# A change to a kernel

A Trainium2 kernel in raw Bass. Each change is traced through the code before it is run; then its result is given, and at the end why.

## The inputs

From the reference program:

~~~python
kernel_name = 'mk_conv_seq_d4_conv_nhwc768_r4_a6371a'
~~~

The reference program's inputs, by name, type and shape:

~~~text
x: float32 [4, 16, 16, 192]
L0_conv_norm1_g: float32 [192]
L0_conv_norm1_b: float32 [192]
L0_conv_qkv_w: float32 [192, 576]
L0_conv_qkv_b: float32 [576]
L0_conv_proj_w: float32 [192, 192]
L0_conv_proj_b: float32 [192]
L0_conv_rel_pos_h: float32 [27, 16]
L0_conv_rel_pos_w: float32 [27, 16]
L0_conv_norm2_g: float32 [192]
L0_conv_norm2_b: float32 [192]
L0_conv_mlp_w1: float32 [192, 768]
L0_conv_mlp_b1: float32 [768]
L0_conv_mlp_w2: float32 [768, 192]
L0_conv_mlp_b2: float32 [192]
L1_conv_wq: float32 [192, 576]
L1_conv_bq: float32 [576]
L1_conv_wk: float32 [192, 576]
L1_conv_bk: float32 [576]
L1_conv_wv: float32 [192, 576]
L1_conv_bv: float32 [576]
L1_conv_rel_pos_0: float32 [31, 48]
L1_conv_rel_pos_1: float32 [31, 48]
L1_conv_wo: float32 [576, 192]
L1_conv_bo: float32 [192]
L1_conv_ln1_scale: float32 [192]
L1_conv_ln1_offset: float32 [192]
L1_conv_ln2_scale: float32 [192]
L1_conv_ln2_offset: float32 [192]
L1_conv_w1: float32 [192, 768]
L1_conv_b1: float32 [768]
L1_conv_w2: float32 [768, 192]
L1_conv_b2: float32 [192]
L2_conv_g1: float32 [192]
L2_conv_beta1: float32 [192]
L2_conv_w_qkv: float32 [192, 576]
L2_conv_b_qkv: float32 [576]
L2_conv_w_proj: float32 [192, 192]
L2_conv_b_proj: float32 [192]
L2_conv_rel_pos_h: float32 [27, 16]
L2_conv_rel_pos_w: float32 [27, 16]
L2_conv_g2: float32 [192]
L2_conv_beta2: float32 [192]
L2_conv_w_fc1: float32 [192, 768]
L2_conv_b_fc1: float32 [768]
L2_conv_w_fc2: float32 [768, 192]
L2_conv_b_fc2: float32 [192]
L3_conv_w1: float32 [2, 8, 24, 24]
L3_conv_b1: float32 [2, 8, 24]
L3_conv_w2: float32 [2, 8, 24, 24]
L3_conv_b2: float32 [2, 8, 24]
~~~

## The kernel

This version passes the check below. Parts that the changes do not touch are left out, as marked.

~~~python
from contextlib import ExitStack
import numpy as np
import concourse.bass as bass
from concourse import mybir
F32 = mybir.dt.float32
F32R = mybir.dt.float32r
ALU = mybir.AluOpType
ACT = mybir.ActivationFunctionType
AX = mybir.AxisListType
NB, IMG, C = 4, 16, 192
TOK = IMG * IMG
NT = NB * TOK
TILES = NT // 128
CK = C // 2
HEADS, HALF = 12, 6
FF = 4 * C
FM = FF // 128
BIG = 2.0 ** 100
EDGE = 14
INNER = EDGE * EDGE
HALF_IN = INNER // 2
RIGHT = IMG * (IMG - EDGE)
BORDER = IMG * IMG - INNER
EDGES = 2 * BORDER
FIRST_EDGE = NB * INNER
PAD_KEYS = INNER - (IMG - EDGE) ** 2
FIRST_PAD = FIRST_EDGE + EDGES
PROBS = 2 * FIRST_EDGE + 2 * EDGES + 4 * EDGES
WINDOWS = 6
FREQ = IMG // 2 + 1
MODES = IMG * FREQ
MT = MODES // 2
NBLK, BS = 8, C // 8
SHRINK = 0.01
class Layer:
    def __init__(self, index, head_dim, window, eps, gelu):
        self.index, self.hd, self.win, self.eps, self.gelu = index, head_dim, window, eps, gelu
        self.pads = IMG % window != 0
        self.dim = HEADS * head_dim
        self.scale = head_dim ** -0.5
        self.per_chunk = CK // head_dim
        self.chunks = HEADS // self.per_chunk
        self.slot = 32 if head_dim == 16 else 64
        self.vcol = 32 if head_dim == 16 else 49
        self.per_group = 128 // self.slot
        self.groups = HEADS // self.per_group
        self.rel = 2 * window - 1
        self.npad = PAD_KEYS if self.pads else 0
        self.keys = NT + self.npad
        self.pc = self.npad // 2
        self.vtiles = 2 * NB + 2 if self.pads else TILES
        self.tiles = 1 if head_dim == 16 else 2
        self.ring = 6 if head_dim == 16 else 4
        parts = 2 if self.tiles == 1 else 1
        self.rel_row = 3 * head_dim if self.tiles == 1 else head_dim
        self.mask_row = self.rel_row + 2 * parts * window
        self.max_row = self.mask_row + (WINDOWS + 2 if self.pads else 0)
        self.rows = self.max_row + 2
        self.depth = (self.rows,) if self.tiles == 1 else (2 * head_dim + 2 * window, self.rows)
        self.aug_dmas = 3 if self.tiles == 1 else 6
        self.score_banks, self.unit_banks = ((2, 3, 4), (5,)) if self.tiles == 1 else ((2, 3), (4, 5))
        self.units = 6 if self.pads else 4
        self.pv_heads = 4 if self.pads else 2
        self.pv_steps = 5 if self.pads else 4
        self.max_units = 6 if self.pads else 4
        self.max_rows = 120 if self.pads else 128
        self.max_cols = 20 if self.pads else 16
        self.max_dmas = 2 if self.pads else 1
        self.per_pair = 4 if self.tiles == 1 else 8
LAYERS = [Layer(0, 16, 14, 1e-5, ACT.Gelu), Layer(1, 48, 16, 1e-5, ACT.Gelu_apprx_tanh),
          Layer(2, 16, 14, 1e-6, ACT.Gelu)]
def border():
    right = [(y, x, 0 if y < EDGE else 2) for y in range(IMG) for x in range(EDGE, IMG)]
    return right + [(y, x, 1) for y in range(EDGE, IMG) for x in range(EDGE)]
def key_constants(L):
    w, parts = L.win, 2 if L.tiles == 1 else 1
    n = L.keys if L.pads else TOK
    hot = np.zeros((w, parts, 2, n), np.float32)
    masks = np.zeros((WINDOWS + 2 if L.pads else 0, n), np.float32)
    ones = np.ones((2, n), np.float32)
    def place(j, kh, kw):
        hot[w - 1 - kh, :, 0, j] = 1
        hot[w - 1 - kw, :, 1, j] = 1
    if not L.pads:
        for j in range(TOK):
            place(j, *divmod(j, IMG))
        hot = hot.transpose(2, 0, 1, 3)
        return np.ascontiguousarray(np.concatenate([hot.reshape(-1, n), masks, ones]))
    for j in range(FIRST_EDGE):
        place(j, *divmod(j % INNER, w))
    for b in range(NB):
        for i, (y, x, window) in enumerate(border()):
            j = edge_keys(b // 2).start + b % 2 * BORDER + i
            place(j, y % w, x % w)
            masks[b % 2 * 3 + window, j] = 1
    j = FIRST_PAD
    real = IMG - w
    for kh in range(w):
        for kw in range(w):
            if kh < real and kw < real:
                continue
            place(j, kh, kw)
            if kw < real:
                masks[WINDOWS, j] = 1
            elif kh < real:
                masks[WINDOWS + 1, j] = 1
            j += 1
    return np.ascontiguousarray(np.concatenate([hot.reshape(-1, n), masks, ones]))
def query_masks():
    m = np.zeros((WINDOWS + 2, NT), np.float32)
    for b in range(NB):
        for i, (_, _, window) in enumerate(border()):
            j = edge_queries(b // 2).start + b % 2 * BORDER + i
            m[:WINDOWS, j] = -BIG
            m[b % 2 * 3 + window, j] = 0
            m[WINDOWS, j] = -BIG if window == 0 else 0
            m[WINDOWS + 1, j] = -BIG if window == 1 else 0
    return m
def edge_queries(k):
    return slice(FIRST_EDGE + k * EDGES, FIRST_EDGE + (k + 1) * EDGES)
def edge_keys(k):
    at = FIRST_EDGE + k * (EDGES + PAD_KEYS)
    return slice(at, at + EDGES)
def inner_keys(b, part=None):
    if part is None:
        return slice(b * INNER, (b + 1) * INNER)
    return slice(b * INNER + part * HALF_IN, b * INNER + (part + 1) * HALF_IN)
def pad_keys_of(pc):
    half = PAD_KEYS // 2
    return slice(FIRST_PAD + pc * half, FIRST_PAD + (pc + 1) * half)
def fourier():
    pos = np.arange(IMG)
    h, w, kh, kw = np.meshgrid(pos, pos, pos, np.arange(FREQ), indexing="ij")
    ang = 2 * np.pi * ((h * kh + w * kw) % IMG) / IMG
    cos, sin = np.cos(ang).reshape(TOK, MODES) / IMG, np.sin(ang).reshape(TOK, MODES) / IMG
    weight = np.tile(np.where((np.arange(FREQ) == 0) | (np.arange(FREQ) == FREQ - 1), 1.0, 2.0), IMG)
    fwd = np.concatenate([cos, -sin], 1)
    inv = np.stack([(cos * weight).T, (-sin * weight).T])
    fwd = fwd.reshape(2, 128, 2 * MODES).transpose(1, 0, 2)
    inv = inv.reshape(2, 2, MT, TOK).transpose(2, 1, 0, 3)
    return np.ascontiguousarray(fwd, np.float32), np.ascontiguousarray(inv, np.float32)
class Count:
    def __init__(self, nc, ctx, name, per_layer, step=1):
        self.sem = ctx.enter_context(nc.semaphore(name))
        self.base = [sum(per_layer[:i]) for i in range(len(per_layer) + 1)]
        self.step = step
    def at(self, layer, i):
        return self.sem, self.step * (self.base[layer] + i + 1)
SLOTS = max(L.ring for L in LAYERS)
MAX_BANK, TR_BANK, O_BANK = (0, 1), 5, (6, 7)
def alternate(main, extra):
    taken = 0
    for i, step in enumerate(main):
        yield step, False
        while taken * len(main) < (i + 1) * len(extra):
            yield extra[taken], True
            taken += 1
def spread(main, extra):
    return [step for step, _ in alternate(main, extra)] if main else extra
def chunk_units(c):
    return [(kind, c, u) for kind in ("q", "k", "rh", "rw") for u in range(2)]
def first_chunk(L, heads):
    early = [("q", 0, 0)] if L.pads else [("q", 0, 0), ("k", 0, 0)]
    out = [(*unit, 4 + k) for k, unit in enumerate(early)]
    out.append(("turn", 0, 1, 2))
    for k, unit in enumerate(u for u in chunk_units(0) if u not in early):
        out.append((*unit, k % 4))
        if L.pads and unit == ("q", 0, 1):
            out.append(("split", 0, 0, 0))
    out += [("aug", h, 0, 0) for h in range(heads)]
    return out + [("v", t, 0, 4 + 2 * (t % 2)) for t in range(L.vtiles)]
# ... lines 172 to 222 left out
def whole_attention(L):
# ... lines 224 to 237 left out
    def lay_out_heads():
        while waiting and waiting[0] < ready and waiting[0] - L.ring < scored:
            out.append(("aug", waiting.pop(0), 0, 0))
    finished = []
# ... lines 242 to 252 left out
        for k, part in enumerate(finished):
# ... lines 254 to 274 left out
    out += finished
    assert not units and not waiting
    return out
def attention_steps(L):
# ... lines 279 to 297 left out
def all_steps():
    for L in LAYERS:
        for step, i, u, bank in attention_steps(L):
            if step in ("next_ln", "next_turn"):
                yield LAYERS[L.index + 1], step[5:], i, u, bank
            else:
                yield L, step, i, u, bank
def build(nc, io, out):
    with ExitStack() as ctx:
        _build(nc, ctx, io, out)
def _build(nc, ctx, io, out):
    def sb(where, name, shape, dt=F32):
        return where.enter_context(nc.sbuf_tensor(name, shape, dt))
    def count(name, per_layer, step=1):
        return Count(nc, ctx, name, per_layer, step)
    X = sb(ctx, "X", [128, TILES, C])
    XNOS = sb(ctx, "XNOS", [128, TILES * C])
    XN = XNOS[:, :].rearrange("p (t c) -> p t c", t=TILES)
    OS = XNOS[:, 0:NT].rearrange("p (k t) -> p k t", k=2)
    XT = sb(ctx, "XT", [CK, 2, NT])
    IDN = sb(ctx, "IDN", [128, 128])
    STAT = sb(ctx, "STAT", [128, TILES, 6])
    MV = sb(ctx, "MV", [128, TILES, 2])
    STD = sb(ctx, "STD", [128, TILES])
    RSTD = sb(ctx, "RSTD", [128, TILES])
    EPS = sb(ctx, "EPS", [128, 2])
    WQKV = sb(ctx, "WQKV", [CK, 2, 3 * max(L.dim for L in LAYERS)])
    COL = [sb(ctx, f"COL{L.index}", [128, 8 + 2 * L.chunks + FM]) for L in LAYERS]
    SKB = [sb(ctx, f"SKB{L.index}", [CK, L.chunks]) for L in LAYERS]
    VB = [sb(ctx, f"VB{L.index}", [128, L.dim]) for L in LAYERS]
    B2 = [sb(ctx, f"B2_{L.index}", [128, C]) for L in LAYERS]
    RB = [sb(ctx, f"RB{L.index}", [CK, 2, L.rel, L.per_chunk]) for L in LAYERS]
    PS = ctx.enter_context(nc.psum_tensor("PS", [128, 8, 512], F32))
    mem = []
    for L in LAYERS:
# ... lines 333 to 335 left out
        m["WP"] = sb(frame, f"WP{n}", [128, L.groups, C])
        attn = ExitStack()
        rw = L.per_chunk * L.win
        m["OT"] = sb(attn, f"OT{n}", [128, L.groups, NT])
        m["REL"] = sb(attn, f"REL{n}", [rw, 2, 2, NT] if L.tiles == 1 else [2 * rw, 2, NT], F32R)
        m["QHL"] = sb(attn, f"QHL{n}", [CK, 3 if L.pads else 2, NT], F32R)
        m["KHL"] = sb(attn, f"KHL{n}", [CK, 3 if L.pads else 2, L.keys], F32R)
        m["QA"] = sb(attn, f"QA{n}", [max(L.depth), L.tiles, L.ring, NT], F32R)
        m["KA"] = sb(attn, f"KA{n}", [max(L.depth), L.tiles, L.ring, L.keys], F32R)
        if L.pads:
            m["q"] = XNOS[0:CK, 0:NT]
            m["k"] = m["OT"][0:CK, :, :].rearrange("p g t -> p (g t)")[:, 0:L.keys]
            m["PT"] = sb(attn, f"PT{n}", [EDGES, 4, PROBS])
            m["XP"] = m["PT"][0:CK, 2:4, 0:NT]
            m["KC"], m["QM"] = m["PT"][0:L.rows - L.rel_row, 0, 0:L.keys], m["PT"][0:WINDOWS + 2, 1, 0:NT]
            m["BV"] = sb(attn, f"BV{n}", [L.pc, HEADS, L.slot])
        else:
            m["q"] = sb(attn, f"QD{n}", [CK, NT])[:, :]
            m["k"] = sb(attn, f"KD{n}", [CK, NT])[:, :]
            m["PT"] = sb(attn, f"PT{n}", [128, 2, 2, NT])
            m["KC"] = sb(attn, f"KC{n}", [L.rows - L.rel_row, TOK])[:, :]
        m["NM"] = sb(attn, f"NM{n}", [L.max_rows, 2, L.max_cols // 2])
        m["HL"] = sb(attn, f"HL{n}", [L.max_rows, 2, L.max_cols], F32R)
        m["NR"] = sb(attn, f"NR{n}", [L.max_cols, 2, L.max_rows], F32R)
        m["V"] = sb(attn, f"V{n}", [128, L.vtiles, HEADS * L.vcol + L.slot - L.vcol])
        m["SUMS"] = sb(attn, f"SUMS{n}", [128, 2, L.per_group * NT // 128])
        attn.close()
        m["HT"] = sb(frame, f"HT{n}", [128, FM, NT])
        m["W1"] = sb(frame, f"W1_{n}", [CK, 2, FF])
        m["W2"] = sb(frame, f"W2_{n}", [128, FM, C])
# ... lines 366 to 368 left out
    spectral.enter_context(nc.sbuf_tensor("under_mlp", [128, 11000], F32))
    FW = sb(spectral, "FW", [128, 2, 2 * MODES])
    GI = sb(spectral, "GI", [MT, 2, 2, TOK])
    WS = sb(spectral, "WS", [CK, 2, 2, 2, CK])
# ... lines 373 to 376 left out
    XF = sb(spectral, "XF", [CK, 2, 2, NB * MODES])
    O1 = sb(spectral, "O1", [CK, 2, 2, NB * MODES])
    O2 = sb(spectral, "O2", [MT, 2, NB, 2, 2, CK])
    SH = sb(spectral, "SH", [MT, 2, 2, 2 * C])
    Y = sb(spectral, "Y", [128, TILES, C])
    spectral.close()
    def per(f):
        return [f(L) for L in LAYERS] + [0]
    dve_step = ctx.enter_context(nc.semaphore("dve_step"))
    x_in = [count(f"x_in{half}", [1, 0, 0, 0], 16) for half in range(2)]
    first_in = count("first_in", [3, 0, 0, 0], 16)
    const_in = count("const_in", [4 * 3 - 1, 0, 0, 0], 16)
    wqkv_in = count("wqkv_in", [1, 1, 1, 0], 16)
    wp_in = count("wp_in", [1, 1, 1, 0], 16)
    mlp_in = count("mlp_in", [2, 2, 2, 0], 16)
    masks_in = count("masks_in", per(lambda L: 2 if L.pads else 1), 16)
    spectral_in = count("spectral_in", [0, 0, 0, 5], 16)
    const_rows = per(lambda L: L.ring * 2)
    aug_const = count("aug_const", const_rows, 16)
    xp_done = count("xp_done", per(lambda L: 2 if L.pads else 0))
    hl_zero = count("hl_zero", [1, 1, 1, 0])
    v_ones = count("v_ones", [1, 1, 1, 0])
    pad_values = count("pad_values", per(lambda L: 1 if L.pads else 0))
    pad_keys = count("pad_keys", per(lambda L: L.chunks if L.pads else 0))
    skb_done = count("skb_done", [1, 1, 1, 0])
    mean_var = count("mean_var", [4, 4, 4, 0])
    std_done = count("std_done", [4, 4, 4, 0])
    xn_done = count("xn_done", [2 * TILES] * 3 + [0])
    xt_psum = count("xt_psum", [8, 8, 8, 0])
    xt_done = count("xt_done", [8, 8, 8, 0])
    v_psum = count("v_psum", per(lambda L: L.vtiles))
    v_done = count("v_done", per(lambda L: L.vtiles))
    two = per(lambda L: 2 * L.chunks)
    psum_of = {kind: count(kind + "_psum", two) for kind in ("q", "k", "rh", "rw")}
    q_done, k_done = count("q_done", two), count("k_done", two)
    rh_done, rw_done = count("rh_done", two), count("rw_done", two)
    rh_hi_done, rw_hi_done = count("rh_hi_done", two), count("rw_hi_done", two)
    one = per(lambda L: L.chunks)
    q_hi, q_lo, k_hi, k_lo = (count(x, one) for x in ("q_hi", "q_lo", "k_hi", "k_lo"))
    aug_in = [count(f"aug_in{r}", per(lambda L: L.aug_dmas * len(range(r, HEADS, L.ring)) * (r < L.ring)), 16)
              for r in range(SLOTS)]
    max_psum = count("max_psum", per(lambda L: HEADS * L.max_units))
    max_done = count("max_done", per(lambda L: HEADS * L.max_units))
    max_hi, max_lo = count("max_hi", [HEADS] * 3 + [0]), count("max_lo", [HEADS] * 3 + [0])
# ... lines 421 to 448 left out
    def aug_at(L, h):
        return aug_in[h % L.ring].at(L.index, (h // L.ring + 1) * L.aug_dmas - 1)
    def max_row_at(L, h):
        return max_row_in[h % 2].at(L.index, (h // 2 + 1) * L.max_dmas - 1)
    def chunk_read(L, c):
        return [aug_at(L, h) for h in range(c * L.per_chunk, (c + 1) * L.per_chunk)]
    def inverses(L, g):
        return io["inverses"][g * L.per_group:(g + 1) * L.per_group, :]
    def values(L, t, h):
        return mem[L.index]["V"][0:v_rows(L, t), t, h * L.vcol:h * L.vcol + L.slot]
    def image(ap):
        return ap.rearrange("r (b y x) -> r b y x", b=NB, y=IMG)
    def by_window(ap, b=NB):
        first = b * INNER
        edges = ap[:, first:first + b * BORDER].rearrange("r (b e) -> r b e", b=b)
        return (ap[:, 0:first].rearrange("r (b y x) -> r b y x", b=b, y=EDGE),
                edges[:, :, 0:RIGHT].rearrange("r b (y x) -> r b y x", y=IMG),
                edges[:, :, RIGHT:].rearrange("r b (y x) -> r b y x", x=EDGE))
    def by_place(ap):
        return ap[:, :, 0:EDGE, 0:EDGE], ap[:, :, :, EDGE:], ap[:, :, EDGE:, 0:EDGE]
    def rel_views(L, m, step, u, bank, low):
        axis, rows = int(step == "rw"), L.per_chunk * L.win
        if L.tiles == 2:
            p = slice(axis * rows, (axis + 1) * rows)
            tile, part = image(m["REL"][p, low, :]), slice(8 * u, 8 * u + 8)
            if step == "rh":
                return [(tile[:, :, part, :], PS[p, bank, :].rearrange("r (y b x) -> r b y x", b=NB, y=8))]
            return [(tile[:, :, :, part], PS[p, bank, :].rearrange("r (x b y) -> r b y x", b=NB, x=8))]
        inner, right, bottom = by_window(m["REL"][:, low, axis, :])
        if step == "rh":
            src = PS[0:rows, bank, :].rearrange("r (y b x) -> r b y x", b=NB, y=8)
            if u == 0:
                return [(inner[:, :, 0:8, :], src[:, :, :, 0:EDGE]), (right[:, :, 0:8, :], src[:, :, :, EDGE:])]
            return [(inner[:, :, 8:, :], src[:, :, 0:EDGE - 8, 0:EDGE]), (right[:, :, 8:, :], src[:, :, :, EDGE:]),
                    (bottom, src[:, :, EDGE - 8:, 0:EDGE])]
        src = PS[0:rows, bank, :].rearrange("r (x b y) -> r b y x", b=NB, x=8)
        if u == 0:
            return [(inner[:, :, :, 0:8], src[:, :, 0:EDGE, :]), (bottom[:, :, :, 0:8], src[:, :, EDGE:, :])]
        return [(inner[:, :, :, 8:], src[:, :, 0:EDGE, 0:EDGE - 8]), (right, src[:, :, :, EDGE - 8:]),
                (bottom[:, :, :, 8:], src[:, :, EDGE:, 0:EDGE - 8])]
    def v_rows(L, t):
        return 128 if not L.pads else HALF_IN if t < 2 * NB else EDGES
    def raw(ap):
        return ap.bitcast(F32) if ap.dtype == F32R else ap
    block = ctx.enter_context(nc.Block())
    @block.sync
    def _(sp):
        for tiles in (slice(0, TILES // 2), slice(TILES // 2, TILES)):
            sp.dma_start(X[:, tiles, :], io["x"].rearrange("(t p) c -> p t c", p=128)[:, tiles, :])\
                .then_inc(x_in[tiles.start > 0].sem, 16)
        for dst, src in ((IDN[:, :], io["idn"]), (EPS[:, :], io["eps"]), (COL[0][:, :], io["col0"])):
            sp.dma_start(dst, src).then_inc(first_in.sem, 16)
        def load_wqkv(n):
            sp.dma_start(WQKV[:, :, 0:3 * LAYERS[n].dim], io[f"wqkv{n}"]).then_inc(wqkv_in.sem, 16)
        def load_constants(L):
            n, m = L.index, mem[L.index]
            rows = L.rows - L.rel_row
            sp.dma_start(m["KC"], io[f"kc{n}"]).then_inc(masks_in.sem, 16)
            if L.pads:
                sp.dma_start(m["QM"], io["qm"]).then_inc(masks_in.sem, 16)
            sp.wait_ge(*masks_in.at(n, 1 if L.pads else 0))
            for s in range(L.ring):
                if L.pads:
                    sp.dma_start(raw(m["KA"][L.rel_row:L.rows, 0, s, :]), m["KC"]).then_inc(aug_const.sem, 16)
                    sp.dma_start(raw(m["QA"][L.mask_row:L.max_row, 0, s, :]), m["QM"]).then_inc(aug_const.sem, 16)
                else:
                    for tile, row, size in ((1, L.rel_row, rows), (0, 2 * L.hd, 2 * L.win)):
                        kdst = raw(m["KA"][row:row + size, tile, s, :])
                        sp.dma_start(kdst.rearrange("r (b t) -> r b t", b=NB),
                                     m["KC"][0:size, :].unsqueeze(1).broadcast_to([size, NB, TOK]))\
                            .then_inc(aug_const.sem, 16)
        def load_proj(n):
            sp.dma_start(mem[n]["WP"][:, :, :], io[f"wp{n}"]).then_inc(wp_in.sem, 16)
        load_wqkv(0)
        for L in LAYERS:
            n = L.index
            for dst, src in ((RB[n][:, :, :, :], io[f"rb{n}"]), (VB[n][:, :], io[f"vb{n}"].partition_broadcast(128)),
                             (B2[n][:, :], io[f"b2_{n}"].partition_broadcast(128)),
                             (COL[n][:, :], io[f"col{n}"]))[:3 if n == 0 else 4]:
                sp.dma_start(dst, src).then_inc(const_in.sem, 16)
        load_proj(0)
        load_constants(LAYERS[0])
        for L, step, h, u, bank in all_steps():
            n, m = L.index, mem[L.index]
            if step == "aug":
                s, c, i = h % L.ring, h // L.per_chunk, h % L.per_chunk
                if h >= L.ring:
                    sp.wait_ge(*scores_psum.at(n, L.units * (h - L.ring + 1) - 1))
                hd, end = L.hd, L.tiles - 1
                mine = slice(i, None, L.per_chunk)
# ... lines 539 to 544 left out
                for dst, src in moves:
                    sp.dma_start(raw(dst), raw(src)).then_inc(aug_in[s].sem, 16)
                sp.wait_ge(*k_lo.at(n, c))
                if L.pads:
# ... lines 549 to 552 left out
                for dst, src in moves:
                    sp.dma_start(raw(dst), raw(src)).then_inc(aug_in[s].sem, 16)
                sp.wait_ge(*rh_done.at(n, 2 * c + 1))
                sp.wait_ge(*rw_done.at(n, 2 * c + 1))
# ... lines 557 to 562 left out
                for dst, src in moves:
                    sp.dma_start(raw(dst), raw(src)).then_inc(aug_in[s].sem, 16)
            elif step == "maxT":
                s, p = h % L.ring, h % 2
                row = m["QA"][L.max_row:L.rows, L.tiles - 1, s, :]
# ... lines 568 to 573 left out
                for dst, src in moves:
                    sp.dma_start(raw(dst), raw(src)).then_inc(max_row_in[p].sem, 16)
            elif step == "weights":
                for wait in chunk_read(L, L.chunks - 1):
# ... lines 578 to 599 left out
            elif step == "ln" and h == 1 and u == 1:
# ... lines 601 to 606 left out
                else:
                    load_constants(LAYERS[n + 1])
            elif step == "down" and h == TILES - 1 and n + 1 < len(LAYERS):
                sp.wait_ge(*x_end.at(n, TILES - 1))
                load_proj(n + 1)
        for half in range(2):
            t = TILES // 2
            sp.wait_ge(*y_done.at(3, (half + 1) * t - 1))
            sp.dma_start(out[half * t * 128:(half + 1) * t * 128, :].rearrange("(t p) c -> p t c", p=128),
                         Y[:, half * t:(half + 1) * t, :]).then_inc(y_out.sem, 16)
        sp.wait_ge(*y_out.at(3, 1))
    @block.gpsimd
    def _(pool):
        def prepare(L):
            n, m = L.index, mem[L.index]
            if n:
                pool.wait_ge(*x_mid.at(n - 1, TILES - 1))
            nc.gpsimd.memset(m["HL"][:, :, :].bitcast(F32), 0.0).then_inc(hl_zero.sem, 1)
            v = m["V"][:, :, 0:HEADS * L.vcol].rearrange("p t (h d) -> p t h d", h=HEADS)
            for t in range(L.vtiles):
                if L.vcol > L.hd + 1:
                    nc.gpsimd.memset(v[:, t, :, L.hd + 1:], 0.0)
                if L.slot > L.vcol:
                    nc.gpsimd.memset(m["V"][:, t, HEADS * L.vcol:], 0.0)
                ins = nc.gpsimd.memset(v[:, t, :, L.hd:L.hd + 1], 1.0)
            ins.then_inc(v_ones.sem, 1)
            if L.pads:
                pool.wait_ge(*const_in.at(0, 10))
                nc.gpsimd.memset(m["BV"][:, :, L.hd + 1:], 0.0)
                nc.gpsimd.memset(m["BV"][:, :, L.hd:L.hd + 1], 1.0)
                nc.gpsimd.tensor_copy(m["BV"][:, :, 0:L.hd],
                                      VB[n][0:L.pc, :].rearrange("p (h d) -> p h d", h=HEADS))\
                    .then_inc(pad_values.sem, 1)
        prepare(LAYERS[0])
        for L, step, i, u, bank in all_steps():
            n, m = L.index, mem[L.index]
            if step in ("q", "k") and u == 1 and not (L.pads and step == "q"):
                part, done, hi_done, lo_done = (m["QHL"], q_done, q_hi, q_lo) if step == "q" else \
                    (m["KHL"], k_done, k_hi, k_lo)
                if i:
                    for wait in chunk_read(L, i - 1):
                        pool.wait_ge(*wait)
                pool.wait_ge(*done.at(n, 2 * i + 1))
                if L.pads:
                    pool.wait_ge(*pad_keys.at(n, i))
                nc.gpsimd.tensor_copy(part[:, 0, :], m[step]).then_inc(hi_done.sem, 1)
                pool.wait_ge(*hi_done.at(n, i))
                if L.pads:
                    nc.gpsimd.tensor_copy(part[:, 1, :], part[:, 0, :].bitcast(F32))
                nc.gpsimd.tensor_tensor(part[:, 2 if L.pads else 1, :], m[step], part[:, 0, :].bitcast(F32),
                                        ALU.subtract).then_inc(lo_done.sem, 1)
            elif step == "turn" and i == 0 and L.pads:
                pool.wait_ge(*xt_done.at(n, 2 * u + 1))
                for k in range(2):
                    for dst, src in zip(by_window(m["XP"][:, k, :]), by_place(image(XT[:, k, :]))):
                        ins = nc.gpsimd.tensor_copy(dst[:, 2 * u:2 * u + 2], src[:, 2 * u:2 * u + 2])
                ins.then_inc(xp_done.sem, 1)
            elif step == "divide":
                pool.wait_ge(*inv_in.at(n, i))
                for k in range(2):
                    o = m["OT"][:, i, k * 512:(k + 1) * 512]
                    nc.gpsimd.tensor_tensor(o, OS[:, k, :], o, ALU.mult).then_inc(o_done.sem, 1)
            elif step == "ln" and i == 1:
                pool.wait_ge(*xn_done.at(n, TILES + 4 * u + 3))
                for t in range(4 * u, 4 * u + 4):
                    ins = nc.gpsimd.tensor_tensor(X[:, t, :], X[:, t, :], B2[n][:, :], ALU.add)
                ins.then_inc(x_biased.sem, 1)
            elif step == "down" and i == 0 and n + 1 < len(LAYERS):
                prepare(LAYERS[n + 1])
        pool.wait_ge(*spectral_in.at(3, 4))
        nc.gpsimd.tensor_scalar(W1N[:, :, :], WS[:, 0, :, 1, :], -1.0, None, ALU.mult).then_inc(w_prep.sem, 1)
        nc.gpsimd.tensor_copy(W2S[:, :, 0, :, :], WS[:, 1, :, :, :])
        nc.gpsimd.tensor_copy(W2S[:, :, 1, 1, :], WS[:, 1, :, 0, :]).then_inc(w_prep.sem, 1)
        nc.gpsimd.tensor_scalar(W2S[:, :, 1, 0, :], WS[:, 1, :, 1, :], -1.0, None, ALU.mult).then_inc(w_prep.sem, 1)
        for u in range(8):
            pool.wait_ge(*s2_biased.at(3, u))
            if u >= 2:
                pool.wait_ge(*s2_done.at(3, u - 2))
            nc.gpsimd.tensor_scalar(SH[:, 1, u % 2, :], SH[:, 0, u % 2, :], SHRINK, -SHRINK, ALU.min, ALU.max)\
                .then_inc(s2_clamped.sem, 1)
    @block.scalar
    def _(act):
        act.wait_ge(*first_in.at(0, 2))
        for L, step, i, u, bank in all_steps():
            n, m = L.index, mem[L.index]
            if step == "ln":
                s, tiles = i, slice(4 * u, 4 * u + 4)
                e = 1 if L.eps == 1e-6 else 0
                act.wait_ge(*mean_var.at(n, 2 * s + u))
                nc.scalar.activation(STD[:, tiles], MV[:, tiles, 1], ACT.Sqrt, bias=EPS[:, e:e + 1])\
                    .then_inc(std_done.sem, 1)
            elif step == "turn":
                s = i
                g = COL[n][0:CK, 4 * s:4 * s + 4]
                for k in range(2):
                    act.wait_ge(*xt_psum.at(n, 4 * s + 2 * u + k))
                    nc.scalar.activation(XT[:, k, u * 512:(u + 1) * 512], PS[0:CK, bank + k, :], ACT.Identity,
                                         scale=g[:, k:k + 1], bias=g[:, 2 + k:3 + k]).then_inc(xt_done.sem, 1)
            elif step in ("q", "k"):
                if i and u == 0:
                    act.wait_ge(*psum_of["rw"].at(n, 2 * (i - 1) + 1))
                    act.wait_ge(*(q_lo if step == "q" else k_lo).at(n, i - 1))
                act.wait_ge(*psum_of[step].at(n, 2 * i + u))
                dst = m[step][:, u * 512:(u + 1) * 512]
                if step == "q":
                    nc.scalar.activation(dst, PS[0:CK, bank, :], ACT.Identity, bias=COL[n][0:CK, 8 + i:9 + i])\
                        .then_inc(q_done.sem, 1)
                else:
                    if i == 0 and u == 0:
                        act.wait_ge(*skb_done.at(n, 0))
                    pieces = [(dst, PS[0:CK, bank, :])]
                    if L.pads and u == 1:
# ... lines 719 to 724 left out
            elif step in ("rh", "rw"):
                act.wait_ge(*psum_of[step].at(n, 2 * i + u))
                if i and u == 0:
                    for wait in chunk_read(L, i - 1):
                        act.wait_ge(*wait)
                for dst, src in rel_views(L, m, step, u, bank, 0):
                    ins = nc.scalar.activation(dst, src, ACT.Copy)
                ins.then_inc((rh_hi_done if step == "rh" else rw_hi_done).sem, 1)
            elif step == "scores":
                h, k = i, u
                j = L.units * h + k
                bank = L.score_banks[j % len(L.score_banks)]
                if L.pads:
                    if h >= 4:
                        act.wait_ge(*pv_done.at(n, L.pv_steps * ((h - 4) // L.pv_heads) + min(k, 4)))
                    size, at, wide = ((HALF_IN, 2 * k * INNER, 2 * INNER) if k < 4 else
                                      (EDGES, 2 * FIRST_EDGE, 2 * EDGES) if k == 4 else
                                      (L.pc, 2 * FIRST_EDGE + 2 * EDGES, 4 * EDGES))
                    dst, src = m["PT"][0:size, h % 4, at:at + wide], PS[0:size, bank, 0:wide]
                else:
                    if h >= 2:
                        act.wait_ge(*pv_done.at(n, L.pv_steps * (h // 2 - 1) + 2 * (k // 2) + 1))
                    dst, src = m["PT"][:, h % 2, k % 2, (k // 2) * 512:(k // 2 + 1) * 512], PS[:, bank, :]
                act.wait_ge(*scores_psum.at(n, j))
                nc.scalar.activation(dst, src, ACT.Exp).then_inc(probs_done.sem, 1)
            elif step == "copy_o":
                act.wait_ge(*pv_done.at(n, (i + 1) * L.per_group // L.pv_heads * L.pv_steps - 1))
                if i:
                    act.wait_ge(*o_done.at(n, 2 * i - 1))
                elif L.pads:
                    act.wait_ge(*q_lo.at(n, L.chunks - 1))
                for k in range(2):
                    pieces = [(OS[:, k, :], PS[:, O_BANK[k], :])]
# ... lines 758 to 763 left out
            elif step == "gelu":
                j = FM * u + i
                act.wait_ge(*up_psum.at(n, j))
                b1 = 8 + 2 * L.chunks + i
                nc.scalar.activation(m["HT"][:, i, u * 512:(u + 1) * 512], PS[:, bank, :], L.gelu,
                                     bias=COL[n][:, b1:b1 + 1]).then_inc(gelu_done.sem, 1)
        act.wait_ge(*spectral_in.at(3, 4))
        for u in range(0, 8, 2):
            b, cc = divmod(u, 2)
            act.wait_ge(*fwd_psum.at(3, u))
            nc.scalar.activation(XF[:, cc, :, b * MODES:(b + 1) * MODES],
                                 PS[0:CK, u, 0:2 * MODES].rearrange("p (r m) -> p r m", r=2), ACT.Copy)\
                .then_inc(fwd_done.sem, 1)
        for u in range(8):
            cc, r, half = u // 4, u // 2 % 2, u % 2
            act.wait_ge(*s1_psum.at(3, u))
            nc.scalar.activation(O1[:, cc, r, half * 2 * MODES:(half + 1) * 2 * MODES], PS[0:CK, u, 0:2 * MODES],
                                 ACT.Relu, bias=SB1[:, cc, r:r + 1]).then_inc(s1_done.sem, 1)
    @block.vector
    def _(dve):
        steps = [0]
        def link(ins):
            steps[0] += 1
            ins.then_inc(dve_step, 1)
            dve.wait_ge(dve_step, steps[0])
        dve.wait_ge(*first_in.at(0, 2))
        for L, step, i, u, bank in all_steps():
# ... lines 791 to 862 left out
            elif step == "max":
# ... lines 864 to 871 left out
                else:
                    dst, src = nm[0:EDGES, 4 + u:5 + u], PS[0:EDGES, bank, 0:EDGES + PAD_KEYS]
                nc.vector.tensor_reduce(dst, src, AX.X, ALU.max, negate=True).then_inc(max_done.sem, 1)
                if u == L.max_units - 1:
                    if h == 0:
                        dve.wait_ge(*hl_zero.at(n, 0))
                    elif h >= 2:
                        dve.wait_ge(*maxT_psum.at(n, h - 2))
# ... lines 880 to 917 left out
        def shrink(u):
            b, mt = divmod(u, 2)
            dve.wait_ge(*s2_clamped.at(3, u))
            view = "p (c r k) -> p r c k"
            nc.vector.tensor_tensor(O2[:, mt, b, :, :, :], SH[:, 0, u % 2, :].rearrange(view, c=2, r=2),
                                    SH[:, 1, u % 2, :].rearrange(view, c=2, r=2), ALU.subtract)\
                .then_inc(s2_done.sem, 1)
# ... lines 925 to 938 left out
    def _(pe):
        free_by = {}
        def claim(bank, event):
            if bank in free_by:
                pe.wait_ge(*free_by[bank])
            free_by[bank] = event
        def mm(dst, lhsT, rhs, start, stop, loose=False):
            return nc.tensor.matmul(dst, lhsT, rhs, start=start, stop=stop, skip_group_check=loose)
        pe.wait_ge(*first_in.at(0, 2))
        for L, step, i, u, bank in all_steps():
# ... lines 949 to 956 left out
                                                   XN[:, 4 * u + t, k * CK:(k + 1) * CK], IDN[:, :])
                    last.then_inc(xt_psum.sem, 1)
            elif step == "v":
                t, rows = i, v_rows(L, i)
                pe.wait_ge(*(xp_done.at(n, 1) if L.pads else xt_done.at(n, 2 * (t // 4) + 1)))
                wide = min(D, 288)
                for g in range(D // wide):
                    claim(bank + g, v_done.at(n, t))
                    for k in range(2):
                        if not L.pads:
                            tokens = XT[:, k, t * 128:(t + 1) * 128]
                        elif t < 2 * NB:
                            tokens = m["XP"][:, k, t * HALF_IN:(t + 1) * HALF_IN]
                        else:
                            tokens = m["XP"][:, k, edge_queries(t - 2 * NB)]
                        last = mm(PS[0:rows, bank + g, 0:wide], tokens,
                                  WQKV[:, k, 2 * D + g * wide:2 * D + (g + 1) * wide], k == 0, k == 1)
                last.then_inc(v_psum.sem, 1)
            elif step in ("q", "k"):
                c, part = i, int(step == "k")
                pe.wait_ge(*wqkv_in.at(n, 0))
                permuted = part and L.pads
                pe.wait_ge(*(xp_done.at(n, 1) if permuted else xt_done.at(n, 2 * u + 1)))
                tokens = m["XP"] if permuted else XT
                claim(bank, (k_done if part else q_done).at(n, 2 * c + u))
                for k in range(2):
                    last = mm(PS[0:CK, bank, :], WQKV[:, k, part * D + c * CK:part * D + (c + 1) * CK],
                              tokens[:, k, u * 512:(u + 1) * 512], k == 0, k == 1)
                last.then_inc(psum_of[step].sem, 1)
            elif step in ("rh", "rw"):
# ... lines 987 to 994 left out
                for y in range(8):
                    at = 8 * u + y
                    last = mm(PS[row0:row0 + rows, bank, y * 64:(y + 1) * 64],
                              RB[n][:, axis, at % L.win:at % L.win + L.win, :],
                              qd[:, :, :, at] if axis else qd[:, :, at, :], True, True)
                last.then_inc(psum_of[step].sem, 1)
            elif step == "max":
                h, s, j = i, i % L.ring, L.max_units * i + u
                bank = MAX_BANK[j % 2]
                if u == 0:
                    pe.wait_ge(*aug_at(L, h))
                    pe.wait_ge(*aug_const.at(n, const_rows[n] - 1))
                claim(bank, max_done.at(n, j))
                if not L.pads:
                    for a in range(2):
                        k = 2 * u + a
                        for tile in range(2):
                            deep = L.depth[0] if tile == 0 else L.max_row
                            last = mm(PS[:, bank, a * TOK:(a + 1) * TOK],
                                      m["QA"][0:deep, tile, s, k * 128:(k + 1) * 128],
                                      m["KA"][0:deep, tile, s, u * TOK:(u + 1) * TOK], tile == 0, tile == 1)
                elif u < NB:
                    for part in range(2):
                        last = mm(PS[0:HALF_IN, bank, part * INNER:(part + 1) * INNER],
                                  m["QA"][0:L.mask_row, 0, s, inner_keys(u, part)],
                                  m["KA"][0:L.mask_row, 0, s, inner_keys(u)], True, True)
                else:
                    at = FIRST_EDGE if u == NB else FIRST_PAD
                    last = mm(PS[0:EDGES, bank, 0:EDGES + PAD_KEYS], m["QA"][0:L.max_row, 0, s, edge_queries(u - NB)],
                              m["KA"][0:L.max_row, 0, s, at:at + EDGES + PAD_KEYS], True, True)
                last.then_inc(max_psum.sem, 1)
            elif step == "maxT":
                h = i
                pe.wait_ge(*max_lo.at(n, h))
                claim(TR_BANK, maxT_done.at(n, h))
                nc.tensor.transpose(PS[0:L.max_cols, TR_BANK, 0:L.max_rows], m["HL"][:, h % 2, :].bitcast(F32),
                                    IDN[0:L.max_rows, 0:L.max_rows]).then_inc(maxT_psum.sem, 1)
            elif step == "scores":
                h, k, s = i, u, i % L.ring
                if k == 0:
                    pe.wait_ge(*max_row_at(L, h))
                j = L.units * h + k
                bank = L.score_banks[j % len(L.score_banks)]
                claim(bank, probs_done.at(n, j))
                if not L.pads:
                    for b in (2 * (k // 2), 2 * (k // 2) + 1):
                        k0 = b * TOK + (k % 2) * 128
                        for tile, deep in enumerate(L.depth):
                            last = mm(PS[:, bank, (b % 2) * TOK:(b % 2 + 1) * TOK],
                                      m["KA"][0:deep, tile, s, k0:k0 + 128],
                                      m["QA"][0:deep, tile, s, b * TOK:(b + 1) * TOK],
# ... lines 1046 to 1062 left out
            elif step == "pv":
# ... lines 1064 to 1069 left out
                o = {(h, k): PS[h % L.per_group * L.slot:(h % L.per_group + 1) * L.slot, O_BANK[k], :]
                     for h in pair for k in range(2)}
                if not L.pads:
                    b = u
                    pe.wait_ge(*probs_done.at(n, L.units * pair[-1] + 2 * (u // 2) + 1))
                    for kc in range(2):
                        for h in pair:
                            last = mm(o[h, b // 2][:, (b % 2) * TOK:(b % 2 + 1) * TOK], values(L, 2 * b + kc, h),
                                      m["PT"][:, h % 2, kc, b * TOK:(b + 1) * TOK],
                                      b % 2 == 0 and kc == 0, kc == 1, True)
                elif u < NB:
                    b = u
                    pe.wait_ge(*probs_done.at(n, L.units * pair[-1] + u))
                    for kc in range(2):
                        at = (2 * b + kc) * INNER
                        for h in pair:
                            last = mm(o[h, b // 2][:, (b % 2) * INNER:(b % 2 + 1) * INNER], values(L, 2 * b + kc, h),
                                      m["PT"][0:HALF_IN, h % 4, at:at + INNER],
                                      b % 2 == 0 and kc == 0, kc == 1, True)
                else:
                    pe.wait_ge(*probs_done.at(n, L.units * pair[-1] + L.units - 1))
                    if i == 0:
                        pe.wait_ge(*pad_values.at(n, 0))
                    for e in range(2):
                        at = 2 * FIRST_EDGE + e * EDGES
                        for h in pair:
                            mm(o[h, e][:, 2 * INNER:], values(L, 2 * NB + e, h),
                               m["PT"][0:EDGES, h % 4, at:at + EDGES], False, False, True)
                        for pc in range(2):
                            at = 2 * FIRST_EDGE + 2 * EDGES + (2 * pc + e) * EDGES
                            for h in pair:
                                last = mm(o[h, e][:, 2 * INNER:], m["BV"][:, h, :],
                                          m["PT"][0:L.pc, h % 4, at:at + EDGES], False, pc == 1, True)
                last.then_inc(pv_done.sem, 1)
            elif step == "proj":
# ... lines 1105 to 1146 left out
        for u in range(8):
# ... lines 1148 to 1150 left out
            mm(PS[0:CK, u, 0:2 * MODES], own, XF[:, cc, r, cols], True, False)
            mm(PS[0:CK, u, 0:2 * MODES], other, XF[:, cc, 1 - r, cols], False, True).then_inc(s1_psum.sem, 1)
        pe.wait_ge(*s1_done.at(3, 7))
        for u in range(8):
# ... lines 1155 to 1170 left out
def _pack(inputs):
    def f(name):
        return np.asarray(inputs[name])
    def cols(v, parts):
        return v.reshape(-1, parts).T
    def rows(w, parts):
        return w.reshape(-1, parts, w.shape[-1]).transpose(1, 0, 2)
# ... lines 1178 to 1182 left out
    for L, (prefix, keys) in zip(LAYERS, names):
# ... lines 1184 to 1194 left out
        at = 0
# ... lines 1196 to 1212 left out
    arrays["eps"] = np.tile(np.array([1e-5, 1e-6], np.float32), (128, 1))
    arrays["fwd"], arrays["inv"] = fourier()
    per = CK // BS
# ... lines 1216 to 1224 left out
def kernel(**inputs):
    import concourse.bacc as _bacc
    from concourse.bass_utils import run_bass_kernel_spmd as _run
    nc = _bacc.Bacc("TRN2", target_bir_lowering=False, num_devices=1)
    arrays = _pack(inputs)
    io = {k: nc.dram_tensor(f"in_{k}", v.shape, F32, kind="ExternalInput").ap() for k, v in arrays.items()}
    io["inverses"] = nc.dram_tensor("inverses", (HEADS, NT), F32).ap()
    out = nc.dram_tensor("out_y", (NT, C), F32, kind="ExternalOutput").ap()
    build(nc, io, out)
    r = _run(nc, [{f"in_{k}": v for k, v in arrays.items()}], core_ids=[0])
    return r.results[0]["out_y"].reshape(NB, IMG, IMG, C)
~~~

## The check

Each version is built for the chip and then run in the instruction-level simulator with its race detector on. The run must end, and the outputs must be finite and agree with the reference within bounds. A version can fail by a data race, a semaphore race, a deadlock, NaN or inf, wrong values, a read of memory that it has not written, or a refusal by the build. The simulator fills memory that was never written with NaN and refuses most reads of bytes that still belong to an earlier tile. The race detector takes semaphore waits and drains, with what follows from them, as order. Queue order serves between TensorE's matmuls and transposes, except in the row-tile case below; on another engine it does not order a compute instruction's write after an earlier compute instruction's read, whatever the distance. It also counts as data races, when nothing orders them, two engines on one PSUM bank and 32-partition quadrant, reads included; two matmuls from different row tiles of one tiling mode into one bank and quadrant; and two Pool instructions in which different Q7 cores both read or both write the same 16 partitions, the cores being counted from each operand's start partition. A wait on an engine's compute instruction covers its earlier compute instructions. Most reads of SBUF or PSUM bytes last written under another tensor's name are refused, padding included.

## Change 1, to the kernel above

~~~diff
--- before.py
+++ after.py
@@ -54,9 +54,9 @@
         parts = 2 if self.tiles == 1 else 1
         self.rel_row = 3 * head_dim if self.tiles == 1 else head_dim
         self.mask_row = self.rel_row + 2 * parts * window
-        self.max_row = self.mask_row + (WINDOWS + 2 if self.pads else 0)
-        self.rows = self.max_row + 2
-        self.depth = (self.rows,) if self.tiles == 1 else (2 * head_dim + 2 * window, self.rows)
+        self.max_row = 126
+        self.rows = 128
+        self.depth = (self.rows,) * self.tiles
         self.aug_dmas = 3 if self.tiles == 1 else 6
         self.score_banks, self.unit_banks = ((2, 3, 4), (5,)) if self.tiles == 1 else ((2, 3), (4, 5))
         self.units = 6 if self.pads else 4
@@ -76,7 +76,7 @@
     w, parts = L.win, 2 if L.tiles == 1 else 1
     n = L.keys if L.pads else TOK
     hot = np.zeros((w, parts, 2, n), np.float32)
-    masks = np.zeros((WINDOWS + 2 if L.pads else 0, n), np.float32)
+    masks = np.zeros((L.max_row - L.mask_row, n), np.float32)
     ones = np.ones((2, n), np.float32)
     def place(j, kh, kw):
         hot[w - 1 - kh, :, 0, j] = 1
@@ -107,7 +107,7 @@
             j += 1
     return np.ascontiguousarray(np.concatenate([hot.reshape(-1, n), masks, ones]))
 def query_masks():
-    m = np.zeros((WINDOWS + 2, NT), np.float32)
+    m = np.zeros((LAYERS[0].max_row - LAYERS[0].mask_row, NT), np.float32)
     for b in range(NB):
         for i, (_, _, window) in enumerate(border()):
             j = edge_queries(b // 2).start + b % 2 * BORDER + i
@@ -345,9 +345,9 @@
         if L.pads:
             m["q"] = XNOS[0:CK, 0:NT]
             m["k"] = m["OT"][0:CK, :, :].rearrange("p g t -> p (g t)")[:, 0:L.keys]
-            m["PT"] = sb(attn, f"PT{n}", [EDGES, 4, PROBS])
+            m["PT"] = sb(attn, f"PT{n}", [128, 4, PROBS])
             m["XP"] = m["PT"][0:CK, 2:4, 0:NT]
-            m["KC"], m["QM"] = m["PT"][0:L.rows - L.rel_row, 0, 0:L.keys], m["PT"][0:WINDOWS + 2, 1, 0:NT]
+            m["KC"], m["QM"] = m["PT"][0:L.rows - L.rel_row, 0, 0:L.keys], m["PT"][0:L.max_row - L.mask_row, 1, 0:NT]
             m["BV"] = sb(attn, f"BV{n}", [L.pc, HEADS, L.slot])
         else:
             m["q"] = sb(attn, f"QD{n}", [CK, NT])[:, :]
@@ -391,10 +391,11 @@
     mlp_in = count("mlp_in", [2, 2, 2, 0], 16)
     masks_in = count("masks_in", per(lambda L: 2 if L.pads else 1), 16)
     spectral_in = count("spectral_in", [0, 0, 0, 5], 16)
-    const_rows = per(lambda L: L.ring * 2)
+    const_rows = per(lambda L: L.ring * (2 if L.pads else 3))
     aug_const = count("aug_const", const_rows, 16)
     xp_done = count("xp_done", per(lambda L: 2 if L.pads else 0))
     hl_zero = count("hl_zero", [1, 1, 1, 0])
+    pt_zero = count("pt_zero", per(lambda L: 1 if L.pads else 0))
     v_ones = count("v_ones", [1, 1, 1, 0])
     pad_values = count("pad_values", per(lambda L: 1 if L.pads else 0))
     pad_keys = count("pad_keys", per(lambda L: L.chunks if L.pads else 0))
@@ -487,7 +488,7 @@
         return [(inner[:, :, :, 8:], src[:, :, 0:EDGE, 0:EDGE - 8]), (right, src[:, :, :, EDGE - 8:]),
                 (bottom[:, :, :, 8:], src[:, :, EDGE:, 0:EDGE - 8])]
     def v_rows(L, t):
-        return 128 if not L.pads else HALF_IN if t < 2 * NB else EDGES
+        return EDGES if L.pads and t >= 2 * NB else 128
     def raw(ap):
         return ap.bitcast(F32) if ap.dtype == F32R else ap
     block = ctx.enter_context(nc.Block())
@@ -517,6 +518,10 @@
                         sp.dma_start(kdst.rearrange("r (b t) -> r b t", b=NB),
                                      m["KC"][0:size, :].unsqueeze(1).broadcast_to([size, NB, TOK]))\
                             .then_inc(aug_const.sem, 16)
+                    zeros = m["KC"][2 * L.win:rows - 2, :]
+                    sp.dma_start(raw(m["QA"][L.mask_row:L.max_row, 1, s, :]).rearrange("r (b t) -> r b t", b=NB),
+                                 zeros.unsqueeze(1).broadcast_to([L.max_row - L.mask_row, NB, TOK]))\
+                        .then_inc(aug_const.sem, 16)
         def load_proj(n):
             sp.dma_start(mem[n]["WP"][:, :, :], io[f"wp{n}"]).then_inc(wp_in.sem, 16)
         load_wqkv(0)
@@ -622,6 +627,8 @@
             if n:
                 pool.wait_ge(*x_mid.at(n - 1, TILES - 1))
             nc.gpsimd.memset(m["HL"][:, :, :].bitcast(F32), 0.0).then_inc(hl_zero.sem, 1)
+            if L.pads:
+                nc.gpsimd.memset(m["PT"][96:128, :, 0:2 * FIRST_EDGE], 0.0).then_inc(pt_zero.sem, 1)
             v = m["V"][:, :, 0:HEADS * L.vcol].rearrange("p t (h d) -> p t h d", h=HEADS)
             for t in range(L.vtiles):
                 if L.vcol > L.hd + 1:
@@ -735,6 +742,8 @@
                 j = L.units * h + k
                 bank = L.score_banks[j % len(L.score_banks)]
                 if L.pads:
+                    if h == 0 and k == 0:
+                        act.wait_ge(*pt_zero.at(n, 0))
                     if h >= 4:
                         act.wait_ge(*pv_done.at(n, L.pv_steps * ((h - 4) // L.pv_heads) + min(k, 4)))
                     size, at, wide = ((HALF_IN, 2 * k * INNER, 2 * INNER) if k < 4 else
@@ -966,7 +975,7 @@
                         if not L.pads:
                             tokens = XT[:, k, t * 128:(t + 1) * 128]
                         elif t < 2 * NB:
-                            tokens = m["XP"][:, k, t * HALF_IN:(t + 1) * HALF_IN]
+                            tokens = m["XP"][:, k, t * HALF_IN:t * HALF_IN + 128]
                         else:
                             tokens = m["XP"][:, k, edge_queries(t - 2 * NB)]
                         last = mm(PS[0:rows, bank + g, 0:wide], tokens,
@@ -1016,8 +1025,8 @@
                 elif u < NB:
                     for part in range(2):
                         last = mm(PS[0:HALF_IN, bank, part * INNER:(part + 1) * INNER],
-                                  m["QA"][0:L.mask_row, 0, s, inner_keys(u, part)],
-                                  m["KA"][0:L.mask_row, 0, s, inner_keys(u)], True, True)
+                                  m["QA"][0:L.max_row, 0, s, inner_keys(u, part)],
+                                  m["KA"][0:L.max_row, 0, s, inner_keys(u)], True, True)
                 else:
                     at = FIRST_EDGE if u == NB else FIRST_PAD
                     last = mm(PS[0:EDGES, bank, 0:EDGES + PAD_KEYS], m["QA"][0:L.max_row, 0, s, edge_queries(u - NB)],
@@ -1084,7 +1093,7 @@
                         at = (2 * b + kc) * INNER
                         for h in pair:
                             last = mm(o[h, b // 2][:, (b % 2) * INNER:(b % 2 + 1) * INNER], values(L, 2 * b + kc, h),
-                                      m["PT"][0:HALF_IN, h % 4, at:at + INNER],
+                                      m["PT"][:, h % 4, at:at + INNER],
                                       b % 2 == 0 and kc == 0, kc == 1, True)
                 else:
                     pe.wait_ge(*probs_done.at(n, L.units * pair[-1] + L.units - 1))
~~~

### Trace

1. Hunks in order.
- `Layer`: `max_row` = 126, `rows` = 128, `depth` = 128 for every tile; sets the partition count of QA, KA and the contraction depths.
- `key_constants`: `masks` gets `max_row - mask_row` rows.
- `query_masks`: 126 − `mask_row` rows.
- PT (padded layers) grows from `EDGES` to 128 partitions; QM view widens.
- `const_rows`: 3 per slot for the unpadded layer.
- New semaphore `pt_zero`.
- `v_rows`: 128 for inner tiles.
- `load_constants`: new DMA of zeros into `QA[mask_row:max_row, 1, s]`.
- Pool `prepare`: memset of `PT[96:128, :, 0:2*FIRST_EDGE]`.
- ScalarE `scores`: waits on `pt_zero`.
- TensorE `v`: 128 tokens per inner tile.
- TensorE `max`, padded inner: depth `max_row`.
- TensorE `pv`: all 128 partitions of PT.

2. Numbers. INNER 196, HALF_IN 98, BORDER 60, EDGES 120, FIRST_EDGE 784, PAD_KEYS 192. Layers 0 and 2 (hd 16, window 14): pads, tiles 1, `rel_row` 48, `mask_row` 48 + 2·2·14 = 104; old `max_row` 112, `rows` 114. Layer 1 (hd 48, window 16): no pads, tiles 2, ring 4, `rel_row` 48, `mask_row` 48 + 32 = 80; old `max_row` 80, `rows` 82, old depth (96 + 32 = 128, 82). New depth (128, 128): tile 0 keeps 128, tile 1 goes from 82 to 128.

3. Do the constant shapes agree? Padded: 56 hot + 22 mask + 2 ones = 80 = 128 − 48, the rows of KC and of `KA[48:128]`. QM has 22 rows for `QA[104:126]`; rows 8..21 are zero on both sides. Layer 1: 32 + 46 + 2 = 80; `zeros = KC[32:78]` is 46 rows and `QA[80:126]` is 46 rows. All match. Only partition counts grow, and bytes are reserved on all 128 partitions anyway, so no space sum is needed.

4. `aug_const` count. Layer 1 issues two KA DMAs plus one QA DMA per slot: 12 increments, `const_rows[1]` = 12. Bases are 0, 12, 24; `aug_const.at(1, 11)` = 16·24 = 384, the total through layer 1. Layer 0 waits for 192, layer 2 for 576. Each wait is a full total, so no partial count meets it. The zeros DMA reads KC after `sp.wait_ge(*masks_in.at(n, 0))`.

5. Is every row of QA and KA written at the new depth? Padded QA: 0..103 by the `aug` moves (bodies left out, unchanged), 104..125 from QM, 126..127 by `maxT` through `QA[L.max_row:L.rows]`. KA: 48..127 from KC. Layer 1 tile 1: QA 80..125 zeros, 126..127 by `maxT`; `max` reads `0:L.max_row` = 0..125 for tile 1, after the `aug_const` wait. The inner padded `max` now spans the mask rows; for inner queries `query_masks` leaves zeros, so the product adds 0. Values are unchanged. The padded `scores` matmuls are left out.

6. `v` with 128 tokens. t = 0 reads XP columns 0..127, t = 7 reads 686..813, inside 0..1023, all written by the `turn` copies under `xp_done.at(n, 1)`. PSUM output is 128 × 192 fp32, within a bank. The VectorE evacuation into V is left out; whether it follows `v_rows` is not printed. The extra rows 98..127 are finite and meet PT rows 98..127 in `pv`.

7. Are PT rows 98..127 zero for `pv`? Exp writes `PT[0:98, h % 4, at:at+392]`, at = 0, 392, 784, 1176, ending at 1568 = 2·784. The memset covers 96..127 over columns 0..1567 of all four slots. Edge units write from column 1568 on, outside it. `pv` waits on `probs_done`, which follows `act.wait_ge(*pt_zero.at(n, 0))`, so both the overwrite of rows 96..97 and the TensorE read come after the memset. `pt_zero` bases are 0, 1, 1: layer 0 waits for 1, layer 2 for 2, matching two increments. The operand is SBUF, start partition 96, legal for GpSimd.

8. Does the memset overlap the PT aliases? XP is partitions 0..95, KC 0..79, QM 0..21; the memset begins at 96. No shared bytes with the SP loads or the XP copies. For layer 2, `pool.wait_ge(*x_mid.at(n - 1, TILES - 1))` precedes it, which follows layer 1's attention.

9. Pool neighbours of the memset, by Q7 core. The Trainium skill, "GPSIMD Engine Reference", warns that consecutive Pool instructions are no barrier between Q7 cores. The check counts cores from each operand's start partition, so the new memset puts core 0 on partitions 96..111 and core 1 on 112..127. The instruction before it, `memset(m["HL"][:, :, :]...)`, writes partitions 0..119 from start 0: partitions 96..111 belong to core 6, 112..119 to core 7. The instructions after it, `memset(v[:, t, :, L.hd + 1:], 0.0)` and `memset(v[:, t, :, L.hd:L.hd + 1], 1.0)`, write partitions 0..127 from start 0, again cores 6 and 7 on 96..127.

10. Does any wait separate them? `.then_inc(hl_zero.sem, 1)` is awaited only by VectorE (`dve.wait_ge(*hl_zero.at(n, 0))`), and `pt_zero` only by ScalarE. In `prepare(LAYERS[0])` no `pool.wait_ge` stands between the HL memset, the PT memset and the V memsets; the first is `const_in.at(0, 10)`, after all of them, and it follows from SP's DMAs only. So two unordered Pool instructions write partitions 96..111 by different cores (6 and 0), which meets the wording of the rule.

11. Is the rule tied to the same bytes? It is worded on the 16 partitions, and the PSUM rule beside it likewise counts disjoint bytes of one bank. HL, V and PT are different tensors, so a byte-based reading would not flag these pairs. Within PT itself, Pool also writes XP on partitions 0..95 from start 0, which never shares a 16-partition group with 96..127. In the old code every printed Pool operand starts at partition 0, so this memset is the first Pool access whose core mapping is shifted. The Trainium skill does not say how a detector scopes this; the check's own sentence names partitions and carries no byte condition.

12. Bytes under another name, layer 2. PT2 reuses SBUF of earlier layers. `pv` reads rows 0..97 written by Exp and rows 98..127 written by the memset, both under PT's name; V rows 98..127 depend on the unprinted evacuation of step 6.

13. Weighing. Shapes, semaphore totals, zero fill and values close in steps 3 to 8. The fault that remains is step 10: the memset from partition 96 stands, without a Pool wait, between Pool writes to the same partitions from start 0. It occurs in `prepare(LAYERS[0])`, the second Pool instruction, on every schedule, so it ranks ahead of anything later. A pass is possible if the rule needs shared bytes; an unwritten V row ranks below. The forecast is a data race between Pool instructions.

Verdict before the run: it fails with a data race (chance of passing: 36 in 100).

### Result

The version failed with a data race.

~~~text
RaceCondition: Serialization hazard (Pool instruction with Q7 core 6 writing SBUF partitions 96-111 then Pool instruction with Q7 core 0 writing SBUF partitions 96-111): the earlier instruction is Pool instruction #5 and engine Pool is only synchronized with Pool instructions through #4 when the current instruction issues; two Q7 cores both reading, or both writing, the same 16 SBUF partitions at the same time can corrupt data and hang the Pool engine (seen on trn2 hardware). Make the Pool engine wait for the earlier instruction's completion before it issues the current one.
Earlier instruction:
I-644 :  PL Memset out=[dt.float32@HL0_set:[[40, 120], [1, 40]]] mode=Const constant=0  update:S[hl_zero]++1
Current instruction:
I-645 :  PL Memset out=[dt.float32@PT0_set+878592:[[9152, 32], [2288, 4], [1, 1568]]] mode=Const constant=0  update:S[pt_zero]++1
~~~

## Trying a fix

Steps 9 and 10 found this: Pool instruction #5, I-644, is the `HL0` memset (core 6, partitions 96-111); I-645 is the `PT0` memset (core 0). Pool must wait on `hl_zero` before it, and on `pt_zero` before the V memsets, where the same core mismatch recurs.

~~~diff
--- before.py
+++ after.py
@@ -629,5 +629,7 @@
             nc.gpsimd.memset(m["HL"][:, :, :].bitcast(F32), 0.0).then_inc(hl_zero.sem, 1)
             if L.pads:
+                pool.wait_ge(*hl_zero.at(n, 0))
                 nc.gpsimd.memset(m["PT"][96:128, :, 0:2 * FIRST_EDGE], 0.0).then_inc(pt_zero.sem, 1)
+                pool.wait_ge(*pt_zero.at(n, 0))
             v = m["V"][:, :, 0:HEADS * L.vcol].rearrange("p t (h d) -> p t h d", h=HEADS)
             for t in range(L.vtiles):
~~~

The first wait covers the HL memset and all earlier Pool work; the second completes the PT memset before any V memset. Both counts come from instructions already issued: `hl_zero` reaches 1 and 3, `pt_zero` 1 and 2, in layers 0 and 2, so no deadlock follows. The risk lies in faults the first one hid: the left-out evacuation of V rows 98..127, and the left-out waits before layer 1's new QA zeros. Both likely hold. Chance of passing: 76 in 100.

The patched version passed the check.

The run confirms both waits together, in the simulator only: the patched version was not run on a chip. The patch cures the fault with completion waits, and Pool gives up the overlap of the `PT` memset with the memsets on either side. No run tested either wait alone, so the need for the second rests on the code. The forecast's "Both likely hold" guessed at left-out lines; the check found no fault there.

## Why change 1 failed

The rule that decides the case comes from the message: two Q7 cores writing the same 16 partitions need a completion wait between them, with no condition on shared bytes. The Trainium skill, "GPSIMD Engine Reference", confirms that Pool instructions are no barrier between cores. Before the change the memsets of `prepare` all start at partition 0, so one core serves each group. By the message such a pair can corrupt data and hang the Pool engine, as seen on trn2 hardware.

The trace in hindsight. Steps 9 and 10 decided it; step 11's doubt is settled: different tensors still race. Step 13's "the second Pool instruction" holds only within `prepare`: by the message the `HL` memset is already Pool instruction #5. Steps 5, 6 and 12 rested on left-out lines (`aug` moves, padded `scores`, V evacuation), and step 11's survey of start partitions on printed operands only; the patched version, differing by two waits, met no fault there in the simulator.

To carry over. When a change adds a Pool instruction, list the Pool instructions before and after it whose operands start at another partition, so that a different core writes the 16 partitions that it writes, or reads those that it reads, in any tensor. Check that in each such pair Pool waits, directly or through another engine, for the earlier instruction's completion before it issues the later one.
